# A change to a kernel

A Trainium2 kernel in raw Bass. Each change is traced through the code before it is run; then its result is given, and at the end why.

## The inputs

From the reference program:

~~~python
kernel_name = 'mk_prb_d1_jaxref_r8_7a434a'
_drawn_inputs = setup_inputs
def setup_inputs(seed: int=0):
    np.random.seed(seed)
    _w = jnp.asarray
    def _L0_attn_setup():
        import jax, jax.numpy as jnp
        import numpy as np
        B, N, D = (8, 128, 512)
        H = 8
        HEAD_DIM = D // H
        E = HEAD_DIM // H
        key = jax.random.key(seed)
        ks = jax.random.split(key, 7)
        s = 0.02
        return {'x': jax.random.normal(ks[0], (B, N, D), dtype=jnp.float32), 'Wqk_w': jax.random.normal(ks[1], (2 * HEAD_DIM, D), dtype=jnp.float32) * s, 'Wqk_b': jnp.zeros((2 * HEAD_DIM,), dtype=jnp.float32), 'Wv_w': jax.random.normal(ks[2], (HEAD_DIM, D), dtype=jnp.float32) * s, 'Wv_b': jnp.zeros((HEAD_DIM,), dtype=jnp.float32), 'Wo_w': jax.random.normal(ks[3], (D, HEAD_DIM), dtype=jnp.float32) * s, 'Wo_b': jnp.zeros((D,), dtype=jnp.float32)}
    _L0_attn_in = _L0_attn_setup()
    def _L0_ffn_setup():
        import jax, jax.numpy as jnp
        import numpy as np
        TOP_K = 2
        key = jax.random.key(seed)
        k0, k1, k2 = jax.random.split(key, 3)
        B, S, D, H, E = (4, 256, 512, 512, 8)
        sc = 1.0 / np.sqrt(D).astype(np.float32)
        x = jax.random.normal(k0, (B, S, D), dtype=jnp.float32)
        W_gate = jax.random.normal(k1, (D, E), dtype=jnp.float32) * sc
        b_gate = jnp.zeros((E,), dtype=jnp.float32)
        W_e = jax.random.normal(k2, (E, D, H), dtype=jnp.float32) * sc
        b_e = jnp.zeros((E, H), dtype=jnp.float32)
        return {'x': x, 'W_gate': W_gate, 'b_gate': b_gate, 'W_e': W_e, 'b_e': b_e}
    _L0_ffn_in = _L0_ffn_setup()
    _d = {'L0_attn_x': _L0_attn_in['x'], 'L0_attn_Wqk_w': _L0_attn_in['Wqk_w'], 'L0_attn_Wqk_b': _L0_attn_in['Wqk_b'], 'L0_attn_Wv_w': _L0_attn_in['Wv_w'], 'L0_attn_Wv_b': _L0_attn_in['Wv_b'], 'L0_attn_Wo_w': _L0_attn_in['Wo_w'], 'L0_attn_Wo_b': _L0_attn_in['Wo_b'], 'L0_ffn_W_gate': _L0_ffn_in['W_gate'], 'L0_ffn_b_gate': _L0_ffn_in['b_gate'], 'L0_ffn_W_e': _L0_ffn_in['W_e'], 'L0_ffn_b_e': _L0_ffn_in['b_e']}
    _x0 = _d['L0_attn_x']
    _d['L0_attn_x'] = jax.random.normal(jax.random.fold_in(jax.random.key(seed), 1), (4, 512, 512), dtype=_x0.dtype)
    del _x0
    return _d
def setup_inputs(seed=0):
    import zlib
    import numpy as np
    out = dict(_drawn_inputs(seed))
    spreads = {'L0_attn_Wqk_b': (0.0, 0.8),
     'L0_attn_Wv_b': (0.0, 0.8),
     'L0_attn_Wo_b': (0.0, 0.1),
     'L0_ffn_b_gate': (0.0, 0.1),
     'L0_ffn_b_e': (0.0, 0.1)}
    factors = {'L0_attn_Wqk_w': 8.0, 'L0_attn_Wv_w': 8.0, 'L0_attn_Wo_w': 8.0}
    for name, (base, spread) in spreads.items():
        noise = np.random.default_rng([zlib.crc32(name.encode()), seed]).standard_normal(out[name].shape)
        drawn = base * np.exp(spread * noise) if base else spread * noise
        out[name] = jnp.asarray(drawn.astype(out[name].dtype))
    for name, factor in factors.items():
        out[name] = (out[name] * factor).astype(out[name].dtype)
    return out
~~~

## The kernel

This version passes the check below. Parts that the changes do not touch are left out, as marked.

~~~python
from contextlib import ExitStack
import concourse.bass as bass
from concourse import mybir
F32 = mybir.dt.float32
F32R = mybir.dt.float32r
BF16 = mybir.dt.bfloat16
F16 = mybir.dt.float16
I32 = mybir.dt.int32
U32 = mybir.dt.uint32
ALU = mybir.AluOpType
ACT = mybir.ActivationFunctionType
AX = mybir.AxisListType
P = 128
B, N, D = 4, 512, 512
T = B * N
NT = T // P
KC = D // P
H, HE = 8, 8
HD = H * HE
G = 2
HG = H // G
NE, F = 8, 512
QT = N // P
NS = (2 * T + NE * (P - 1)) // P
NSE = NS + NS % 2
NF = 8
NC = 2 * NT
EPS = 1e-5
BY_128 = 1.5 * 2.0 ** 30
VC = HE + 1
V0 = 2 * HD
GC = V0 + H * VC
PW = GC + NE
RI = 6
RW = 5
RING = 3
GROUPS = ((0, 2), (2, 4), (4, 6), (6, 8), (8, 12), (12, 16))
RX = 14
XF = 12
LATE = 4
NW = 2 * LATE
SCALES_AT = {0: 4, 2: 5}
SPLIT_STEP = dict(zip((5, 7, 9, 11, 13, 15), range(NW - 2)))
W_STEP = {0: 0, 1: 1, 3: 2, 5: 3, 7: 4, 9: 5, 11: 6, 12: 7}
LATE_STEP = {13: (LATE,), 14: (LATE + 1,), 15: (LATE + 2, LATE + 3)}
TOPS_AT = {8: (0,), **{i: (2 * i - 17, 2 * i - 16) for i in range(9, NT)}}
AFTER = NE - 1
K_LAY, Q_LAY = (0, 1, 1, 1), (0, 2, 0, 2)
FREE_0, FREE_1 = NT, 2 * NT
SCORES_AT = 5, 21
FIRST_UNIT_AT = NS - 2
assert SCORES_AT[0] + H * QT // 2 <= SCORES_AT[1] and SCORES_AT[1] + H * QT // 2 <= FIRST_UNIT_AT
TURNED_AT = {(0, 1): ("max", 1, 1), (0, 5): ("k", 3, 0), (0, 7): ("q", 3, 0), (1, 0): ("max", 2, 0), (1, 1): ("k", 3, 1), (1, 4): ("q", 3, 1), (2, 0): ("max", 2, 1), (2, 7): ("max", 3, 0), (3, 3): ("max", 3, 1)}
OUT_AT = (("o", 1), ("turn", 3), ("out", 5), ("out", 5), ("out", 7), ("out", 7))
LAST_OUT_AT = (("o", 2), ("turn", 3), ("out", 4), ("out", 4), ("out", 6), ("out", 7))
TURNS_AT = {18: ("k", 1), 20: ("q", 1), 32: ("k", 2), 34: ("q", 2)}
SCORES_IN = (0, 0, 2, 2, 2, 2, 1, 2, 1, 2, 1, 0, 1, 1, 2, 1, 2, 0, 2, 0, 1, 2, 0, 2, 1, 1, 1, 1, 2, 0, 1, 1, 1, 2, 2, 0, 2, 1, 2, 2, 2, 1, 1, 1, 0, 2, 0, 2, 1, 2, 1, 2, 0, 0, 0, 0, 0, 0, 0, 0, 0, 0, 0, 0)
FREE_AT = {e: (2 * T + (e + 1) * (P - 1)) // P for e in (3, 4, 5)}
BY_ROWS = [(b, g) for b in range(B - 1) for g in range(G)]
def attention_and_experts(nc, x, wqk, bqk, wv, bv, wo, bo, wg, bg, we, be, out):
    x_rows = x.rearrange("b n d -> (b n) d")
    out_rows = out.rearrange("b n d -> (b n) d")
    xn_dram = nc.dram_tensor("xn_rows", (T, D), F32).ap()
    y_dram = nc.dram_tensor("expert_rows", (NS * P, F), F32).ap()
    ctx = ExitStack()
    with ctx:
        def sb(name, shape, dt, where=ctx):
            return where.enter_context(nc.sbuf_tensor(name, shape, dt))
        def sem(name):
            return ctx.enter_context(nc.semaphore(name))
        ident = sb("ident", [P, P], F32)
        ones = sb("ones", [P, P], BF16)
        const_era = ExitStack()
        before = sb("before", [P, P], BF16, const_era)
        ramp = sb("ramp", [P, P], F32, const_era)
        lower = sb("lower", [P, NE, NE], F32, const_era)
        const_era.close()
        max_rows = sb("max_rows", [2 * QT * HG, G, P], F32R)
        eps_t = sb("eps_t", [P, 1], F32)
        bias_o = sb("bias_o", [P, D], F32)
        wo_hi = sb("wo_hi", [P, D], F32R)
        wo_lo = sb("wo_lo", [P, D], F32R)
        proj = sb("proj", [P, NT, PW], F32)
        slots_i = sb("slots_i", [P, 2, NT], I32)
        gather_i = sb("gather_i", [P, NS], I32)
        expert_i = sb("expert_i", [P, NS], I32)
        row_mid = sb("row_mid", [P, 4, D], F32)
        chosen_era = ExitStack()
        top_v = sb("top_v", [P, NT, 8], F32, chosen_era)
        top_i = sb("top_i", [P, NT, 8], U32, chosen_era)
        stats = sb("stats", [P, 4, 6], F32, chosen_era)
        mv = sb("mv", [P, NT, 2], F32, chosen_era)
        small = sb("small", [P, 8, NT], F32, chosen_era)
        chosen_era.close()
        v_first_0 = sb("v_first_0", [P, HG, 2 * VC], F32)
        v_second_0 = sb("v_second_0", [P, QT, HG, 2 * VC], F32)
        max_cols = sb("max_cols", [P, G, 2, QT, HG], F32)
        sb("chosen_gap", [P, 2 * NT * 8 + 4 * 6 + NT * 2 + 8 * NT - (1 + QT) * HG * 2 * VC - 2 * H * QT], F32)
        row_max = sb("row_max", [P, 2, H, QT], F32)
        rows_era = ExitStack()
        row_in = sb("row_in", [P, RI, D], F32, rows_era)
        rows_era.close()
        rout = ExitStack()
        hot_tile = sb("hot_tile", [P, NC // 2, NF, 2], F16, rout)
        hot_val = sb("hot_val", [P, NC // 2, NF, 2], F16, rout)
        slot_p = sb("slot_p", [P, 2, NT, NE], F32, rout)
        pick = sb("pick", [P, 2, NT, NE], F32, rout)
        mask = sb("mask", [P, NT + 1, NE], BF16, rout)
        mask_last = sb("mask_last", [P, 1, NE], BF16, rout)
        tri = sb("tri", [P, NE, NE], F32, rout)
        rout_gap = sb("rout_gap", [P, 3 * D - 2 * NC // 2 * NF - 4 * NT * NE - (NT + 2) * NE // 2 - NE * NE], F32, rout)
        ecol = sb("ecol", [P, 4, NE], F32, rout)
        te_cmp = sb("te_cmp", [P, NS, NE], F32, rout)
        te_f = sb("te_f", [P, NS], F32, rout)
        slot_q = sb("slot_q", [P, 2, NC], F16, rout)
        hot_tile_2 = sb("hot_tile_2", [P, NC // 2, NSE - NF, 2], F16, rout)
        hot_val_2 = sb("hot_val_2", [P, NC // 2, NSE - NF, 2], F16, rout)
        rout.close()
        sb("row_in_place", [P, RI, D], F32)
        turned_era = ExitStack()
        t_hi = sb("t_hi", [P, 2, D], F32R, turned_era)
        t_lo = sb("t_lo", [P, 2, D], F32R, turned_era)
        turned_era.close()
        hot_row = sb("hot_row", [P, NC // 2, P, 2], F16)
        sub = ExitStack()
        ramp_i = sb("ramp_i", [P, P], I32, sub)
        ramp_2 = sb("ramp_2", [P, P, 2], F16, sub)
        token_2 = sb("token_2", [P, 2, NT], F16, sub)
        token_i = sb("token_i", [P, 2, NT], I32, sub)
        wp_hi = sb("wp_hi", [P, KC, PW], F32R, sub)
        wp_lo = sb("wp_lo", [P, KC, PW], F32R, sub)
        bias_p = sb("bias_p", [P, PW], F32, sub)
        sub.close()
        lay_0 = sb("lay_0", [P, QT, G * P], F32)
        k_t0 = sb("k_t0", [P, G, N], F32R)
        q_t0 = sb("q_t0", [P, G, N], F32R)
        era = ExitStack()
        bias_e = sb("bias_e", [P, NE, F], F32, era)
        w_split = sb("w_split", [P, NE, 2, KC, F], F32R, era)
        era.close()
        res = sb("res", [P, 4, D], F32)
        o_sum = sb("o_sum", [P, 2, N], F32)
        o_tok = sb("o_tok", [P, QT, P], F32)
        o_exact = sb("o_exact", [P, QT, HD], F32)
        o_inv = sb("o_inv", [P, QT, HG, G], F32)
        sb("bias_gap", [P, NE * F - 4 * D - 2 * N - QT * P - QT * HD - QT * H], F32)
        lay_1 = sb("lay_1", [P, QT, G * P], F32)
        lay_2 = sb("lay_2", [P, QT, G * P], F32)
        k_t1 = sb("k_t1", [P, G, N], F32R)
        q_t1 = sb("q_t1", [P, G, N], F32R)
        k_t2 = sb("k_t2", [P, G, N], F32R)
        q_t2 = sb("q_t2", [P, G, N], F32R)
        probs = sb("probs", [P, 2, HG, N], F32)
        k_t3 = sb("k_t3", [P, G, N], F32R)
        q_t3 = sb("q_t3", [P, G, N], F32R)
        o_t = sb("o_t", [P, N], F32R)
        acc = sb("acc", [P, NT, D], F32)
        v_first = sb("v_first", [P, B - 2, HG, 2 * VC], F32)
        v_second = sb("v_second", [P, NT - 2 * QT, HG, 2 * VC], F32)
        lay = [lay_0, lay_1, lay_2]
        k_t = [k_t0, k_t1, k_t2, k_t3]
        q_t = [q_t0, q_t1, q_t2, q_t3]
        ps_l = ctx.enter_context(nc.psum_tensor("ps_l", [P, 4, 512], F32))
        ps_r = ctx.enter_context(nc.psum_tensor("ps_r", [P, RING, 512], F32))
        ps_o = ctx.enter_context(nc.psum_tensor("ps_o", [P, 512], F32))
        ps_y, ps_t = ps_l[:, 0:2, :], ps_l[:, 2:4, :]
        weights_in = sem("weights_in")
        gate_in = sem("gate_in")
        wo_in = sem("wo_in")
        bias_o_in = sem("bias_o_in")
        biases_in = sem("biases_in")
        bias_spread = sem("bias_spread")
        bias_kept = sem("bias_kept")
        gate_turned = sem("gate_turned")
        wo_turned = sem("wo_turned")
        wo_split = sem("wo_split")
        wo_doubled = sem("wo_doubled")
        consts_ready = sem("consts_ready")
        pool_step = sem("pool_step")
        dve_step = sem("dve_step")
        weights_turned = sem("weights_turned")
        weights_split = sem("weights_split")
        sums_ready = sem("sums_ready")
        x_in = [sem(f"x_in{s}") for s in range(RX)]
        xn_out = [sem(f"xn_out{s}") for s in range(4)]
        var_ready = sem("var_ready")
        root_ready = sem("root_ready")
        norm_ready = sem("norm_ready")
        xn_made = sem("xn_made")
        turned = sem("turned")
        hi_made = sem("hi_made")
        lo_made = sem("lo_made")
        projected = sem("projected")
        proj_kept = sem("proj_kept")
        w_in = [sem(f"w_in{s}") for s in range(RW)]
        late_in = [sem(f"late_in{s}") for s in range(NE - LATE)]
        w_hi_made = sem("w_hi_made")
        w_lo_made = sem("w_lo_made")
        bias_e_in = [sem(f"bias_e_in{k}") for k in range(2)]
        mask_ready = sem("mask_ready")
        ramp_ready = sem("ramp_ready")
        counted = sem("counted")
        experts_known = sem("experts_known")
        hot_ready = sem("hot_ready")
        pairs_ready = sem("pairs_ready")
        values_hot = sem("values_hot")
        tokens_found = sem("tokens_found")
        gather_ready = sem("gather_ready")
        rows_in = [sem(f"rows_in{s}") for s in range(RI)]
        rows_turned = sem("rows_turned")
        rows_hi = sem("rows_hi")
        rows_lo = sem("rows_lo")
        half_turned = sem("half_turned")
        half_hi = sem("half_hi")
        half_lo = sem("half_lo")
        y_made = sem("y_made")
        y_biased = sem("y_biased")
        y_done = sem("y_done")
        y_out = [sem(f"y_out{s}") for s in range(4)]
        k_laid = [sem(f"k_laid{b}") for b in range(B)]
        q_laid = [sem(f"q_laid{b}") for b in range(B)]
        misc_filled = sem("misc_filled")
        freed_by_act = sem("freed_by_act")
        freed_by_dve = sem("freed_by_dve")
        scores_ready = sem("scores_ready")
        max_laid = sem("max_laid")
        max_moved = sem("max_moved")
        logits_ready = sem("logits_ready")
        exp_done = sem("exp_done")
        pv_done = sem("pv_done")
        values_wide = sem("values_wide")
        o_kept = sem("o_kept")
        o_laid = sem("o_laid")
        acc_in = [sem(f"acc_in{i}") for i in range(NT)]
# ... lines 235 to 240 left out
        def first_values(b):
            return v_first[:, b - 1] if b else v_first_0[:]
        def second_values(b):
            return v_second[:, QT * (b - 1):QT * b] if b else v_second_0[:]
        def unit_jobs(b, u):
            jobs = [TURNED_AT[b, u]] if (b, u) in TURNED_AT else []
            parts = [0]
            for kind, at in (() if b == 0 else LAST_OUT_AT if b == B - 1 else OUT_AT):
                if at == u:
                    jobs.append((kind, b - 1, parts[0] if kind == "out" else 0))
                parts[0] += kind == "out"
            if (b, u) == (B - 1, 2 * HG - 2):
                jobs.append(("o", b, 0))
            return jobs
        def tile_jobs(n):
            if n in TURNS_AT:
                kind, b = TURNS_AT[n]
                return [(kind, b, g) for g in range(G)]
            return {14: [("max", 0, 0)], 22: [("max", 0, 1)], 30: [("max", 1, 0)],
                    FIRST_UNIT_AT: [("first", 0, j) for j in range(HG)]}.get(n, [])
        def batch_scores(b, first, count):
            return [("score", b, HG * (a // (HG * QT)) + a % HG, a // HG % QT) for a in range(first, first + count)]
        def tile_scores(n):
            for b in range(2):
                k = n - SCORES_AT[b]
                if 0 <= k < H * QT // 2 and k % 2 == 0:
                    return batch_scores(b, 2 * k, HG)
            return []
        def tile_maxima(n):
            for b in range(2):
                k = n - SCORES_AT[b]
                if 0 <= k < H * QT // 2:
                    return batch_scores(b, 2 * k, 2)
            return []
        def spread_scores():
            halves = [[] for t in range(2 * 2 * HG * B)]
            left = [("score", b, g * HG + j, i) for b in range(2, B) for g in range(G) for i in range(QT) for j in range(HG)]
            for t, count in enumerate(SCORES_IN):
                for _ in range(count):
                    taken = [item[2] % HG for item in halves[t]] + [2 * (t % 2), 2 * (t % 2) + 1]
                    item = [item for item in left if item[2] % HG not in taken][0]
                    left.remove(item)
                    halves[t].append(item)
            return halves
        half_scores = spread_scores()
        TAIL = ("o", 0), ("o", 1), ("turn", 0), ("out", 0), ("turn", 1), ("out", 1), ("out", 2), ("out", 3), ("out", 4)
        LAST = 2 * HG * B - 1
        query_halves = [slice(N // 2 * part, N // 2 * (part + 1)) for part in range(2)]
        ring = [("k", 0, 0), ("k", 0, 1), ("q", 0, 0), ("q", 0, 1)]
        for n in range(NS):
            ring += tile_scores(n) + tile_jobs(n)
        for b in range(B):
            for u in range(2 * HG):
                t = 2 * (2 * HG * b + u)
                ring += half_scores[t] + unit_jobs(b, u) + half_scores[t + 1]
        in_tiles = 4 + sum(len(tile_scores(n) + tile_jobs(n)) for n in range(NS))
        last_jobs = [job for u in range(HG, 2 * HG) for job in unit_jobs(B - 1, u)]
        in_bank = {item: n % (RING + 1) if n < in_tiles else (n - in_tiles) % RING for n, item in enumerate(ring)}
        in_bank |= {job: n % (RING - 1) for n, job in enumerate(last_jobs)}
        user_before = {item: [other for other in ring[:n] if in_bank[other] == in_bank[item]][-1:] for n, item in enumerate(ring)}
        KEPT = ("k", "q", "max", "turn", "first")
        score_no = {item: n for n, item in enumerate(item for item in ring if item[0] == "score")}
        misc_no = {item: n for n, item in enumerate(item for item in ring if item[0] != "score")}
        act_no = {item: n for n, item in enumerate(item for item in ring if item[0] in KEPT)}
        dve_no = {item: n for n, item in enumerate(item for item in ring if item[0] not in KEPT)}
        group_scores = {(b, g): [item for item in ring if item[0] == "score" and item[1] == b and item[2] // HG == g] for b in range(B) for g in range(G)}
        def ring_bank(item):
            return ps_r[:, in_bank[item], :] if in_bank[item] < RING else ps_o[:]
        def wait_kept(eng, item):
            if item[0] in KEPT:
                eng.wait_ge(freed_by_act, act_no[item] + 1)
            else:
                eng.wait_ge(freed_by_dve, dve_no[item] + 1)
        def wait_bank(eng, item):
            for other in user_before[item]:
                wait_kept(eng, other)
        def wait_moved(eng, b, g):
            eng.wait_ge(max_moved, 16 * 2 * QT * (G * b + g + 1))
        def wait_filled(eng, job):
            eng.wait_ge(misc_filled, misc_no[job] + 1)
        def wait_tail(eng, kind, part):
            eng.wait_ge(misc_filled, len(misc_no) + TAIL.index((kind, part)) + 1)
        first_half_2 = ps_r[:, in_bank[ring[0]], 0:D // 2]
        def logit_pair(half):
            return (ps_t, ps_y)[half]
        def last_sums(part):
            return (ps_o[:], ps_r[:, RING - 1, :])[part]
        def tail_bank(i):
            return (ps_l[:, 2, :], ps_r[:, 2, :], ps_o[:], ps_l[:, 3, :], ps_r[:, 0, :])[i]
        def v_columns(ap):
            return ap[:, :, V0:GC].rearrange("p c (h e) -> p c h e", e=VC)
        ramp_ps, lower_ps = ps_t[:, 0, 0:NSE], ps_t[:, 0, NE * NE:2 * NE * NE].rearrange("p (e f) -> p e f", e=NE)
        pairs_ps, tokens_ps = ps_t[:, 0, P:2 * P], ps_t[:, 0, 3 * P + 2 * NC:3 * P + 3 * NC]
        ramp_pairs = pairs_ps.bitcast(F16).rearrange("p (c k) -> p c k", k=2)
        token_pairs = tokens_ps[:, 0:NC // 2].bitcast(F16).rearrange("p (j k) -> p j k", k=2)
        place = ps_t[:, 0, 2 * P:2 * P + NT * NE].rearrange("p (i e) -> p i e", e=NE)
        slot_f = ps_t[:, 0, 3 * P:3 * P + NC].rearrange("p (r i) -> p r i", r=2)
        assert NSE <= NE * NE and 2 * NE * NE <= P and NT * NE <= P and T <= 2 ** 11 and (NT - 2) % 2 == 0
        slot_t = ps_t[:, 0, 3 * P + NC:3 * P + 2 * NC].rearrange("p (r i) -> p r i", r=2)
        wp_ps = ps_r[:, 0:2, :].rearrange("p a (c n) -> p (a c) n", c=2)[:, :, 0:3 * HD]
        def x_buf(i):
            at = i % RX
            if at < RI:
                return row_in[:, at, :]
            return w_split[:, NE - 1, (at - RI) // KC, (at - RI) % KC, :].bitcast(F32)
        def x_landed(eng, i):
            eng.wait_ge(x_in[i % RX], 16 * (i // RX + 1))
        gate_ps = ps_y[:, 0, 0:KC * NE]
        gate_t = gate_ps.rearrange("p (e c) -> p c e", c=KC)
        wo_ps = ps_t[:, 1, :].rearrange("k (c p) -> k c p", c=KC)
        bias_ps = ps_y[:, 1, 0:PW]
        gate_raw = w_split[0:KC, NE - 2, 1, 0:2, :].bitcast(F32).rearrange("c a n -> c (a n)")
        bias_row = w_split[0:1, NE - 2, 1, 2, 0:PW].bitcast(F32)
        one_row = w_split[0:1, NE - 2, 1, 3, 0:P].bitcast(F32)
        def by_columns(w):
            return w[:].rearrange("k (p c) -> k c p", c=KC)
        def weight_buf(n):
            return w_split[:, NE - 2, 0, n, :].bitcast(F32)
        def norm_group(i):
            return [first <= i < end for first, end in GROUPS].index(True)
        def lay_out(eng, step, steps, b, which):
            s, first, hi_at, lo_at, laid = ((0, 0.0, (2, 10), 18, q_laid[b]) if which == "q" else
                                            (1, 1.0, (2, 18), 10, k_laid[b]))
            exact = proj[:, QT * b:QT * (b + 1), 0:2 * HD].rearrange("p i (h e s) -> p i h e s", e=HE, s=2)[:, :, :, :, s]
            heads = lay[(Q_LAY if which == "q" else K_LAY)[b]][:].rearrange("p i (h c) -> p i h c", c=32)
            for at in hi_at:
                eng.tensor_copy(heads[:, :, :, at:at + HE].bitcast(F32R), exact).then_inc(step, 1)
            eng.memset(heads[:, :, :, 0:2], first).then_inc(step, 1)
            steps[0] += 3
            eng.wait_ge(step, steps[0])
            eng.tensor_tensor(heads[:, :, :, lo_at:lo_at + HE], exact, heads[:, :, :, hi_at[0]:hi_at[0] + HE],
                              ALU.subtract).then_inc(laid, 1)
        block = ctx.enter_context(nc.Block())
        @block.sync
        def _(sp):
            def load_x(i):
                if i >= RX:
                    sp.wait_ge(xn_made, i - RX + 1)
                sp.dma_start(x_buf(i), x_rows[i * P:(i + 1) * P, :]).then_inc(x_in[i % RX], 16)
            def load_w(c):
                if c >= RW:
                    sp.wait_ge(w_hi_made, c - RW + 1)
                e, half = divmod(c, 2)
                src = we[e].rearrange("(c p) h -> p c h", p=P)[:, 2 * half:2 * half + 2, :]
                sp.dma_start(w_split[:, e, 1, 2 * half:2 * half + 2, :].bitcast(F32), src).then_inc(w_in[c % RW], 16)
            def load_late(e):
                if e == NE - 1:
                    sp.wait_ge(xn_made, RX)
                sp.dma_start(w_split[:, e, 1, :, :].bitcast(F32), we[e].rearrange("(c p) h -> p c h", p=P)).then_inc(late_in[e - LATE], 16)
            for i in range(XF):
                load_x(i)
            for i in range(NT):
                sp.wait_ge(xn_made, i + 1)
                sp.dma_start(xn_dram[i * P:(i + 1) * P, :], row_mid[:, i % 4, :]).then_inc(xn_out[i % 4], 16)
                if i + XF < NT:
                    load_x(i + XF)
                if i in W_STEP:
                    load_w(W_STEP[i])
                for e in LATE_STEP.get(i, ()):
                    load_late(e)
            def load_bias_e(k):
                es = slice(NE // 2 * k, NE // 2 * (k + 1))
                sp.dma_start(bias_e[:, es, :], be[es, :].rearrange("(a e) h -> a e h", a=1).to_broadcast([P, NE // 2, F])).then_inc(bias_e_in[k], 16)
            sp.wait_ge(projected, NT)
            sp.wait_ge(proj_kept, NT)
            load_bias_e(0)
            sp.wait_ge(rows_turned, 2)
            load_bias_e(1)
            def move_max(b, g):
                if (b, g) != (0, 0):
                    sp.wait_ge(max_moved, 16 * 2 * QT * (G * b + g))
                wait_kept(sp, ("max", b, g))
                for s in range(2):
                    for i in range(QT):
                        rows = slice((s * QT + i) * HG, (s * QT + i + 1) * HG)
                        sp.dma_start(q_t[b][s:P:32, g, i * P:(i + 1) * P].bitcast(F32), max_rows[rows, g, :].bitcast(F32)).then_inc(max_moved, 16)
            def load_acc(i):
                sp.dma_start(acc[:, i, :], x_rows[i * P:(i + 1) * P, :]).then_inc(acc_in[i], 16)
            MOVES_AT = {15: (0, 0), 23: (0, 1), 31: (1, 0)}
            ACC_AT = {FREE_AT[3] - 1: range(0, 7), FREE_AT[4] - 1: range(7, 15), FREE_AT[5] - 1: range(15, NT)}
            for n in range(NS):
                sp.wait_ge(y_done, n + 1)
                sp.dma_start(y_dram[n * P:(n + 1) * P, :], row_mid[:, n % 4, :]).then_inc(y_out[n % 4], 16)
                if n in MOVES_AT:
                    move_max(*MOVES_AT[n])
                for i in ACC_AT.get(n, ()):
                    load_acc(i)
            def store(i):
                if i < NT - QT:
                    wait_kept(sp, ("out", i // QT, i % QT))
                elif i < NT - 1:
                    sp.wait_ge(res_made, i - (NT - QT) + 1)
                else:
                    for part in range(2):
                        sp.wait_ge(last_made, part + 1)
                        cs = query_halves[part]
                        sp.dma_start(out_rows[i * P:(i + 1) * P, cs], res[:, i % 4, cs]).then_inc(res_out[i % 4], 16)
                    return
                sp.dma_start(out_rows[i * P:(i + 1) * P, :], res[:, i % 4, :]).then_inc(res_out[i % 4], 16)
            move_max(1, 1)
            move_max(2, 0)
            for i in range(NT):
                if i == QT:
                    move_max(2, 1)
                store(i)
            for s in range(4):
                sp.wait_ge(res_out[s], 16 * (NT // 4 + (s == (NT - 1) % 4)))
        @block.gpsimd
        def _(pool):
            steps = [0]
            def link(ins):
                steps[0] += 1
                ins.then_inc(pool_step, 1)
                pool.wait_ge(pool_step, steps[0])
            link(pool.memset(ident[:], 0.0))
            pool.affine_select(out=ident[:], in_=ident[:], compare_op=ALU.not_equal, fill=1.0, base=0,
                               pattern=[[-1, P]], channel_multiplier=1).then_inc(consts_ready, 1)
            pool.memset(eps_t[:], EPS).then_inc(consts_ready, 1)
            link(pool.memset(ones[:], 1.0))
            pool.affine_select(out=before[:], in_=ones[:], compare_op=ALU.is_gt, fill=0.0, base=0,
                               pattern=[[1, P]], channel_multiplier=-1).then_inc(consts_ready, 1)
            link(pool.iota(ramp_i[:], pattern=[[1, P]], base=0, channel_multiplier=0))
            pool.tensor_copy(ramp[:], ramp_i[:]).then_inc(consts_ready, 1)
            pool.iota(token_i[:], pattern=[[0, 2], [P, NT]], base=0, channel_multiplier=1).then_inc(consts_ready, 1)
            link(pool.memset(lower[:], 1.0))
            pool.affine_select(out=lower[:], in_=lower[:], compare_op=ALU.is_gt, fill=0.0, base=0,
                               pattern=[[1, NE], [-1, NE]], channel_multiplier=0).then_inc(consts_ready, 1)
            def root(g):
                ts = slice(*GROUPS[g])
                pool.wait_ge(var_ready, g + 1)
                link(pool.tensor_scalar(small[:, 0, ts], mv[:, ts, 1], EPS, None, ALU.add))
                pool.tensor_tensor(small[:, 2, ts], small[:, 0, ts], small[:, 4, ts], ALU.pow).then_inc(root_ready, 1)
            def pool_scales(g):
                ts = slice(*GROUPS[g])
                mean, d, r, a, s = mv[:, ts, 0], small[:, 0, ts], small[:, 2, ts], small[:, 1, ts], small[:, 3, ts]
                pool.wait_ge(var_ready, g + 1)
                link(pool.tensor_scalar(d, mv[:, ts, 1], EPS, None, ALU.add))
                link(pool.tensor_tensor(r, d, small[:, 4, ts], ALU.pow))
                link(pool.tensor_tensor(a, r, d, ALU.mult))
                link(pool.tensor_tensor(d, a, r, ALU.mult))
                link(pool.tensor_scalar(a, d, 0.5, -1.5, ALU.mult, ALU.add))
                link(pool.tensor_tensor(s, a, r, ALU.mult))
                pool.tensor_tensor(small[:, 6, ts], mean, s, ALU.mult).then_inc(norm_ready, 1)
                pool.tensor_scalar(small[:, 5, ts], s, -1.0, None, ALU.mult).then_inc(norm_ready, 1)
            def low_half(c):
                e, half = divmod(c, 2)
                pool.wait_ge(w_in[c % RW], 16 * (c // RW + 1))
                pool.wait_ge(w_hi_made, c + 1)
                cs = slice(2 * half, 2 * half + 2)
                pool.tensor_tensor(w_split[:, e, 1, cs, :], w_split[:, e, 1, cs, :].bitcast(F32), w_split[:, e, 0, cs, :].bitcast(F32),
                                   ALU.subtract).then_inc(w_lo_made, 1)
            for w in (wp_hi, wp_lo):
                pool.memset(v_columns(w[:])[:, :, :, HE].bitcast(F32), 0.0).then_inc(sums_ready, 1)
            pool.memset(bias_row[:, V0:GC].rearrange("p (h e) -> p h e", e=VC)[:, :, HE], float(HD) ** 0.5).then_inc(sums_ready, 1)
            pool.memset(one_row, 1.0).then_inc(sums_ready, 1)
            link(pool.memset(small[:, 4, :], -0.5))
            root(0)
            root(1)
            pool_scales(2)
            pool_scales(3)
            pool.wait_ge(wo_in, 16)
            pool.tensor_copy(weight_buf(2).rearrange("p (c r k) -> p c r k", c=KC, r=2),
                             weight_buf(3)[:, 0:KC * HD].rearrange("p (c k) -> p c k", c=KC).unsqueeze(2).to_broadcast([P, KC, 2, HD])).then_inc(wo_doubled, 1)
            pool.wait_ge(consts_ready, 6)
            pool.tensor_copy(ramp_2[:], ramp[:].unsqueeze(2).to_broadcast([P, P, 2])).then_inc(pairs_ready, 1)
            pool.tensor_copy(token_2[:], token_i[:]).then_inc(pairs_ready, 1)
            for c in range(NW - 1):
                if c in SCALES_AT:
                    pool_scales(SCALES_AT[c])
                low_half(c)
            pool.wait_ge(projected, NT)
            pool.wait_ge(proj_kept, NT)
            pool.wait_ge(ramp_ready, 4)
            link(pool.memset(lay_0[:], 0.0))
            lay_out(pool, pool_step, steps, 0, "k")
            low_half(NW - 1)
            wait_filled(pool, ("k", 0, 1))
            lay_out(pool, pool_step, steps, 0, "q")
            for s in range(4):
                pool.wait_ge(xn_out[s], 16 * NT // 4)
            pool.wait_ge(xn_made, NT)
            pool.wait_ge(gather_ready, 1)
            def gather(n):
                if n >= RI:
                    pool.wait_ge(rows_turned, n - RI + 1)
                pool.indirect_dma_start(row_in[:, n % RI, :], None, xn_dram,
                                        bass.IndirectOffsetOnAxis(ap=gather_i[:, n:n + 1], axis=0)).then_inc(rows_in[n % RI], 16)
            for n in range(RI):
                if n == 3:
                    pool.wait_ge(experts_known, 1)
                    pool.wait_ge(gather_ready, 2)
                gather(n)
            pool.wait_ge(half_bias, 1)
            def widen(b):
                tiles = slice(QT * b, QT * (b + 1))
                heads = proj[:, tiles, V0:GC].rearrange("p i (g j e) -> p i g j e", g=G, e=VC)
                pool.tensor_copy(first_values(b)[:, :, 0:VC], heads[:, 0, 0]).then_inc(values_wide, 1)
                pool.tensor_copy(second_values(b)[:, :, :, VC:2 * VC], heads[:, :, 1]).then_inc(values_wide, 1)
            for n in range(NS):
                if n == 10:
                    pool.memset(v_first_0[:, :, VC:2 * VC], 0.0).then_inc(values_wide, 1)
                    pool.memset(v_second_0[:, :, :, 0:VC], 0.0).then_inc(values_wide, 1)
                    widen(0)
                pool.wait_ge(y_relu, n + 1)
                pool.tensor_tensor(row_mid[:, n % 4, :], row_mid[:, n % 4, :], bias_o[:], ALU.add).then_inc(y_done, 1)
                if n + RI < NS:
                    gather(n + RI)
                if n == FREE_0 - 1:
                    pool.wait_ge(y_made, FREE_0)
                    link(pool.memset(lay_1[:], 0.0))
                    lay_out(pool, pool_step, steps, 1, "k")
                if n == FREE_0:
                    link(pool.memset(lay_2[:], 0.0))
                    lay_out(pool, pool_step, steps, 1, "q")
                if n == 23:
                    wait_filled(pool, ("k", 1, 1))
                    lay_out(pool, pool_step, steps, 2, "k")
                if n == 26:
                    wait_filled(pool, ("q", 0, 1))
                    lay_out(pool, pool_step, steps, 2, "q")
                if n == 36:
                    wait_filled(pool, ("k", 2, 1))
                    lay_out(pool, pool_step, steps, 3, "k")
            wait_filled(pool, ("q", 1, 1))
            lay_out(pool, pool_step, steps, 3, "q")
            pool.wait_ge(y_made, NS)
            pool.memset(v_first[:, :, :, VC:2 * VC], 0.0).then_inc(values_wide, 1)
            pool.memset(v_second[:, :, :, 0:VC], 0.0).then_inc(values_wide, 1)
            widen(1)
            for s in range(4):
                pool.wait_ge(y_out[s], 16 * ((NS - s + 3) // 4))
            def add_rows(i, r):
                if r == 0:
                    pool.wait_ge(acc_in[i], 16)
                else:
                    pool.wait_ge(y_added[i], 16)
                pool.indirect_dma_start(acc[:, i, :], None, y_dram,
                                        bass.IndirectOffsetOnAxis(ap=slots_i[:, r, i:i + 1], axis=0),
                                        compute_op=ALU.add).then_inc(y_added[i], 16)
            for i in range(NT + 2):
                if i == 6:
                    widen(2)
                if i < NT:
                    add_rows(i, 0)
                if i >= 2:
                    add_rows(i - 2, 1)
        @block.scalar
        def _(act):
            def row(ap):
                return ap.rearrange("(a d) -> a d", a=1).to_broadcast([P, ap.shape[0]])
            act.dma_start(weight_buf(0), wqk).then_inc(weights_in, 16)
            act.dma_start(weight_buf(1)[0:HD], wv).then_inc(weights_in, 16)
            act.dma_start(gate_raw, wg.rearrange("(c p) e -> c (p e)", p=P)).then_inc(gate_in, 16)
            act.wait_ge(consts_ready, 2)
            act.activation(small[:, 7, 0:1], eps_t[:], ACT.Exp)
            def one(ap):
                return ap.rearrange("(a d) -> a d", a=1)
            act.dma_start(bias_row[:, 0:2 * HD], one(bqk)).then_inc(biases_in, 16)
            act.dma_start(bias_row[:, V0:GC].rearrange("p (h e) -> p h e", e=VC)[:, :, 0:HE], one(bv).rearrange("a (h e) -> a h e", e=HE)).then_inc(biases_in, 16)
            act.dma_start(bias_row[:, GC:PW], one(bg)).then_inc(biases_in, 16)
            act.dma_start(weight_buf(3)[:, 0:KC * HD], wo.rearrange("(p c) k -> p (c k)", c=KC)).then_inc(wo_in, 16)
            def split_w(c):
                e, half = divmod(c, 2)
                if c < NW:
                    act.wait_ge(w_in[c % RW], 16 * (c // RW + 1))
                else:
                    act.wait_ge(late_in[e - LATE], 16)
                act.activation(w_split[:, e, 0, 2 * half:2 * half + 2, :], w_split[:, e, 1, 2 * half:2 * half + 2, :].bitcast(F32),
                               ACT.Copy).then_inc(w_hi_made, 1)
            def hi(i):
                act.wait_ge(turned, i + 1)
                if i >= 2:
                    act.wait_ge(projected, i - 1)
                act.activation(t_hi[:, i % 2, :], ps_t[:, i % 2, :], ACT.Copy).then_inc(hi_made, 1)
            def projection_halves():
                act.wait_ge(weights_turned, 1)
                act.activation(wp_hi[:, :, 0:V0], wp_ps[:, :, 0:V0], ACT.Copy).then_inc(weights_split, 1)
                act.activation(v_columns(wp_hi[:])[:, :, :, 0:HE], wp_ps[:, :, V0:3 * HD].rearrange("p c (h e) -> p c h e", e=HE),
                               ACT.Copy).then_inc(weights_split, 1)
# ... lines 620 to 657 left out
            def rows_high(n):
                if n == 0:
                    act.wait_ge(half_turned, 1)
                    act.activation(t_hi[:, 0, 0:D // 2], ps_t[:, 0, 0:D // 2], ACT.Copy).then_inc(half_hi, 1)
                    act.wait_ge(rows_turned, 1)
                    act.activation(t_hi[:, 0, D // 2:D], first_half_2, ACT.Copy).then_inc(rows_hi, 1)
                    return
                act.wait_ge(rows_turned, n + 1)
                if n >= 2:
                    act.wait_ge(y_made, n - 1)
                act.activation(t_hi[:, n % 2, :], ps_t[:, n % 2, :], ACT.Copy).then_inc(rows_hi, 1)
            def relu(n):
                act.wait_ge(y_biased, n + 1)
                act.activation(row_mid[:, n % 4, :], row_mid[:, n % 4, :], ACT.Relu, scale=0.5).then_inc(y_relu, 1)
            def keep(kind, b, g):
# ... lines 673 to 678 left out
                if kind == "k":
                    if b == 2:
                        act.wait_ge(y_made, FREE_1)
                    dst = k_t[b][:, g, :]
                elif kind == "q" or kind == "max" and (b, g) not in BY_ROWS:
                    dst = q_t[b][:, g, :]
                elif kind == "max":
                    if b >= 1:
                        wait_moved(act, b - 1, g)
# ... lines 688 to 694 left out
            def exponentials(n, half):
                act.wait_ge(logits_ready, 2 * n + half - 1)
                if n == 1:
                    act.wait_ge(y_made, NS)
                if half == 0 and n >= 2:
                    act.wait_ge(pv_done, n - 1)
                for cs in query_halves if (n, half) == (LAST, 1) else [slice(0, N)]:
                    act.activation(probs[:, n % 2, 2 * half:2 * half + 2, cs], logit_pair(half)[:, :, cs], ACT.Exp).then_inc(exp_done, 1)
# ... lines 703 to 719 left out
            def keep_o(units):
                act.wait_ge(pv_done, units)
                b = (units - 1) // (2 * HG)
                if b >= 1:
                    wait_filled(act, ("o", b - 1, 0))
                act.activation(o_sum[:, 0, :], ps_o[:], ACT.Copy).then_inc(o_kept, 1)
# ... lines 726 to 750 left out
        def _(dve):
            steps = [0]
            def link(ins):
                steps[0] += 1
                ins.then_inc(dve_step, 1)
                dve.wait_ge(dve_step, steps[0])
            def moments(i):
                x_landed(dve, i)
                link(dve.bn_stats(stats[:, i % 4, :], x_buf(i)))
                dve.bn_aggr(mv[:, i, :], stats[:, i % 4, :]).then_inc(dve_step, 1)
                steps[0] += 1
            def variance(g):
                ts = slice(*GROUPS[g])
                dve.wait_ge(dve_step, steps[0])
                dve.tensor_scalar(ps_o[:, ts], mv[:, ts, 1], EPS, None, ALU.add).then_inc(var_ready, 1)
            ENDS = {end - 1 for first, end in GROUPS[2:]}
            def later_moments(i):
                x_landed(dve, i)
                link(dve.bn_stats(stats[:, i % 4, :], x_buf(i)))
                dve.bn_aggr(mv[:, i, :], stats[:, i % 4, :]).then_inc(var_ready if i in ENDS else dve_step, 1)
                steps[0] += i not in ENDS
            def scales(g):
                ts = slice(*GROUPS[g])
                r, mean = small[:, 2, ts], mv[:, ts, 0]
                d, a, c, s = (ps_o[:, k * NT:(k + 1) * NT][:, ts] for k in range(4))
                dve.wait_ge(var_ready, g + 1)
                dve.wait_ge(root_ready, g + 1)
                link(dve.scalar_tensor_tensor(out=a, in0=r, scalar=-0.5, in1=d, op0=ALU.mult, op1=ALU.mult))
                link(dve.scalar_tensor_tensor(out=c, in0=r, scalar=1.0, in1=a, op0=ALU.mult, op1=ALU.mult))
                link(dve.scalar_tensor_tensor(out=s, in0=c, scalar=1.5, in1=r, op0=ALU.add, op1=ALU.mult))
                dve.scalar_tensor_tensor(out=small[:, 6, ts], in0=mean, scalar=-1.0, in1=s,
                                         op0=ALU.mult, op1=ALU.mult).then_inc(norm_ready, 1)
                dve.tensor_copy(small[:, 5, ts], s).then_inc(norm_ready, 1)
            def low(i):
                dve.wait_ge(hi_made, i + 1)
                if i >= 2:
                    dve.wait_ge(projected, i - 1)
                dve.tensor_tensor(t_lo[:, i % 2, :], ps_t[:, i % 2, :], t_hi[:, i % 2, :].bitcast(F32),
                                  ALU.subtract).then_inc(lo_made, 1)
            def keep_proj(i):
                dve.wait_ge(projected, i + 1)
                if i == 0:
                    dve.wait_ge(bias_kept, 1)
                dve.tensor_tensor(proj[:, i, :], ps_y[:, i % 2, 0:PW], bias_p[:], ALU.add).then_inc(proj_kept, 1)
            def top(i):
                dve.wait_ge(proj_kept, i + 1)
                logits = proj[:, i, GC:PW]
                link(dve.max(top_v[:, i, :], logits))
                dve.max_index(top_i[:, i, :], top_v[:, i, :], logits).then_inc(dve_step, 1)
                steps[0] += 1
# ... lines 801 to 828 left out
            def choose(first, end, chosen):
                ts = slice(first, end)
                dve.wait_ge(dve_step, steps[0])
                link(dve.tensor_copy(top_f[:, :, ts], top_i[:, ts, 0:2].rearrange("p i r -> p r i")))
                link(dve.tensor_tensor(pick[:, :, ts], ramp[:, 0:NE].unsqueeze(1).unsqueeze(1).to_broadcast([P, 2, end - first, NE]),
                                       top_f[:, :, ts].unsqueeze(3).to_broadcast([P, 2, end - first, NE]), ALU.is_equal))
                dve.tensor_reduce(chosen, pick[:, :, ts].rearrange("p r i e -> p i e r"), AX.X, ALU.max).then_inc(mask_ready, 1)
            dve.wait_ge(consts_ready, 6)
            dve.memset(mask[:, NT - 1:NT + 1, :], 0.0).then_inc(mask_ready, 1)
# ... lines 838 to 855 left out
            def tiles_hot(hot, first, end):
                return dve.tensor_tensor(hot[:], ramp_pairs[:, first:end, :].unsqueeze(1).to_broadcast([P, NC // 2, end - first, 2]),
                                         tiles.unsqueeze(2).to_broadcast([P, NC // 2, end - first, 2]), ALU.is_equal)
            def tokens_hot(val, hot, count):
                return dve.tensor_tensor(val[:], hot[:], token_pairs.unsqueeze(2).to_broadcast([P, NC // 2, count, 2]), ALU.mult)
# ... lines 861 to 881 left out
            def late_low(c):
                e, half = divmod(c, 2)
                dve.wait_ge(late_in[e - LATE], 16)
                dve.wait_ge(w_hi_made, c + 1)
                cs = slice(2 * half, 2 * half + 2)
                dve.tensor_tensor(w_split[:, e, 1, cs, :], w_split[:, e, 1, cs, :].bitcast(F32), w_split[:, e, 0, cs, :].bitcast(F32),
                                  ALU.subtract).then_inc(w_lo_made, 1)
# ... lines 889 to 892 left out
            def rows_low(n):
                if n == 0:
                    dve.wait_ge(half_hi, 1)
                    dve.tensor_tensor(t_lo[:, 0, 0:D // 2], ps_t[:, 0, 0:D // 2], t_hi[:, 0, 0:D // 2].bitcast(F32),
                                      ALU.subtract).then_inc(half_lo, 1)
                    dve.wait_ge(rows_hi, 1)
                    dve.tensor_tensor(t_lo[:, 0, D // 2:D], first_half_2, t_hi[:, 0, D // 2:D].bitcast(F32),
                                      ALU.subtract).then_inc(rows_lo, 1)
                    return
                dve.wait_ge(rows_hi, n + 1)
                dve.tensor_tensor(t_lo[:, n % 2, :], ps_t[:, n % 2, :], t_hi[:, n % 2, :].bitcast(F32),
                                  ALU.subtract).then_inc(rows_lo, 1)
            late_low(NW)
            dve.wait_ge(experts_known, 1)
            def maximum(item):
                kind, b, h, i = item
                dve.wait_ge(scores_ready, score_no[item] + 1)
                if b >= 2 and item == group_scores[b, 0][0]:
                    dve.wait_ge(max_laid, 2 * (b - 1))
                dve.tensor_reduce(row_max[:, b % 2, h, i:i + 1], ring_bank(item), AX.X, ALU.max).then_inc(freed_by_dve, 1)
            def lay_max(b, g):
                wait_kept(dve, group_scores[b, g][-1])
                mx = row_max[:, b % 2, HG * g:HG * (g + 1), :].rearrange("p h i -> p i h")
                if (b, g) in BY_ROWS:
                    if b >= 1:
                        wait_filled(dve, ("max", b - 1, g))
                    high, rest = max_cols[:, g, 0], max_cols[:, g, 1]
                else:
# ... lines 921 to 947 left out
            def lay_sums(bank, ts):
                count = ts.stop - ts.start
                sums = bank.rearrange("p (i j c) -> p i j c", j=HG, c=32)[:, ts, :, 0:G * VC].rearrange("p i j (g e) -> p i j g e", g=G)
                exact = o_exact[:, ts].rearrange("p i (g j e) -> p i g j e", g=G, e=HE)
                link(dve.reciprocal(o_inv[:, ts], sums[:, :, :, :, HE]))
                link(dve.tensor_tensor(exact[:, :, 0], sums[:, :, :, 0, 0:HE],
                                       o_inv[:, ts, :, 0].unsqueeze(3).to_broadcast([P, count, HG, HE]), ALU.mult))
                return dve.tensor_tensor(exact[:, :, 1], sums[:, :, :, 1, 0:HE],
                                         o_inv[:, ts, :, 1].unsqueeze(3).to_broadcast([P, count, HG, HE]), ALU.mult)
            def lay_both(b):
                job = ("o", b, 0)
                wait_filled(dve, job)
                if b >= 1:
                    wait_filled(dve, ("turn", b - 1, 0))
                lay_sums(ring_bank(job), slice(0, QT)).then_inc(freed_by_dve, 1)
                wait_kept(dve, job)
                link(dve.tensor_copy(o_tok[:, :, 0:HD].bitcast(F32R), o_exact[:]))
                dve.tensor_tensor(o_tok[:, :, HD:2 * HD], o_exact[:], o_tok[:, :, 0:HD], ALU.subtract).then_inc(o_laid, 1)
# ... lines 966 to 979 left out
            def result(b, i):
                n = QT * b + i
                job = ("out", b, i)
                dve.wait_ge(y_added[n], 32)
                if n >= 4:
                    dve.wait_ge(res_out[n % 4], 16 * (n // 4))
                wait_filled(dve, job)
                dve.tensor_tensor(res[:, n % 4, :], ring_bank(job), acc[:, n, :], ALU.add).then_inc(freed_by_dve, 1)
            def serve(jobs):
                for kind, b, g in jobs:
                    if kind == "o":
                        if b < B - 1:
                            lay_both(b)
                        else:
                            lay_o(b, g)
                    elif kind == "out":
                        result(b, g)
# ... lines 997 to 1026 left out
        def _(pe):
            def unread_ones(count):
                for _ in range(count):
                    pe.matmul(ps_r[:, 2, :], ones[:], ones[:].unsqueeze(1).to_broadcast([P, KC, P]), start=True, stop=True)
# ... lines 1031 to 1045 left out
            def turn(i):
                pe.wait_ge(xn_made, i + 1)
                if i >= 2:
                    pe.wait_ge(lo_made, i - 1)
                for c in range(KC):
                    mm = pe.transpose(ps_t[:, i % 2, c * P:(c + 1) * P], row_mid[:, i % 4, c * P:(c + 1) * P], ident[:])
                mm.then_inc(turned, 1)
# ... lines 1053 to 1074 left out
            def fill(kind, b, g):
                job = (kind, b, g)
                wait_bank(pe, job)
                bank = ring_bank(job)
                if (b, g) in BY_ROWS and kind == "max":
                    pe.wait_ge(max_laid, 2 * b + g + 1)
                    mm = pe.transpose(bank[0:2 * QT * HG, 0:P], max_cols[:, g].rearrange("p s i j -> p (s i j)"), ident[:])
                elif kind in ("k", "q", "max"):
                    if kind == "k":
                        pe.wait_ge(k_laid[b], 1)
# ... lines 1085 to 1105 left out
            def scores(item):
                kind, b, h, i = item
                g, rows = h // HG, slice(32 * (h % HG), 32 * (h % HG) + 32)
                if item == group_scores[b, g][0]:
                    wait_kept(pe, ("k", b, g))
                    wait_kept(pe, ("q", b, g))
                wait_bank(pe, item)
                pe.matmul(ring_bank(item), q_t[b][rows, g, i * P:(i + 1) * P], k_t[b][rows, g, :], start=True, stop=True).then_inc(scores_ready, 1)
            def first_logits(job):
                rows = slice(32 * job[2], 32 * job[2] + 32)
                wait_moved(pe, 0, 0)
                wait_bank(pe, job)
                pe.matmul(ring_bank(job), k_t[0][rows, 0, 0:P], q_t[0][rows, 0, :], start=True, stop=True).then_inc(misc_filled, 1)
            def logits(b, u, half):
# ... lines 1120 to 1127 left out
                if kt == 0 and half == 0:
                    if (b, g) in BY_ROWS:
                        wait_moved(pe, b, g)
                    else:
                        wait_kept(pe, ("max", b, g))
                for k in range(2):
                    j = 2 * half + k
# ... lines 1135 to 1168 left out
            def last_rows(part):
                pe.wait_ge(y_added[NT - 1], 32)
                pe.wait_ge(exp_done, 2 * LAST - 1)
                cs = query_halves[part]
                pe.matmul(tail_bank(QT - 1 + part)[:, cs], ident[:], acc[:, NT - 1, cs], start=True, stop=False)
            def unread(count, columns=D, bank=ps_r[:, 2, :]):
                for _ in range(count):
                    pe.matmul(bank[:, 0:columns], ones[:], ones[:].unsqueeze(1).to_broadcast([P, columns // P, P]), start=True, stop=True)
# ... lines 1177 to 1197 left out
            def list_tokens(hot, first, end):
                for c in range(NC):
                    g, r, k = c // 4, c // 2 % 2, c % 2
                    if first == 0 and c % 4 == 0:
                        pe.wait_ge(hot_ready, g + 1)
                    j = r * NT // 2 + g
                    mm = pe.matmul(ps_y[:, 1, first:end], hot_row[:, j, :, k], hot[:, j, :, k], start=(c == 0), stop=(c == NC - 1))
                mm.then_inc(tokens_found, 1)
# ... lines 1206 to 1230 left out
            for n in range(NS):
                last = max(1, min(n, NE - 1))
                e = pe.value_load(expert_i[0:1, n:n + 1], min_val=0, max_val=last)
                if 0 < n < NS - 1:
# ... lines 1235 to 1316 left out
_INS = ['L0_attn_x', 'L0_attn_Wqk_w', 'L0_attn_Wqk_b', 'L0_attn_Wv_w', 'L0_attn_Wv_b', 'L0_attn_Wo_w', 'L0_attn_Wo_b',
        'L0_ffn_W_gate', 'L0_ffn_b_gate', 'L0_ffn_W_e', 'L0_ffn_b_e']
_OUTS = [((B, N, D), 'float32')]
def kernel(**inputs):
# ... lines 1321 to 1326 left out
    for name in _INS:
        a = _np.ascontiguousarray(inputs[name])
        arrays[f"in_{name}_dram"] = a
        args.append(nc.dram_tensor(f"in_{name}_dram", a.shape, _mybir.dt.from_np(a.dtype), kind="ExternalInput").ap())
    for i, (shape, dtype) in enumerate(_OUTS):
        dt = _mybir.dt.from_np(_np.dtype(dtype))
        args.append(nc.dram_tensor(f"out_{i}_dram", shape, dt, kind="ExternalOutput").ap())
# ... lines 1334 to 1337 left out
~~~

## The check

Each version is built for the chip and then run in the instruction-level simulator with its race detector on. The run must end, and the outputs must be finite and agree with the reference within bounds. A version can fail by a data race, a semaphore race, a deadlock, NaN or inf, wrong values, a read of memory that it has not written, or a refusal by the build. The simulator fills memory that was never written with NaN and refuses most reads of bytes that still belong to an earlier tile.

## Change 1, to the kernel above

~~~diff
--- before.py
+++ after.py
@@ -50,13 +50,13 @@
 SCORES_AT = 5, 21
 FIRST_UNIT_AT = NS - 2
 assert SCORES_AT[0] + H * QT // 2 <= SCORES_AT[1] and SCORES_AT[1] + H * QT // 2 <= FIRST_UNIT_AT
-TURNED_AT = {(0, 1): ("max", 1, 1), (0, 5): ("k", 3, 0), (0, 7): ("q", 3, 0), (1, 0): ("max", 2, 0), (1, 1): ("k", 3, 1), (1, 4): ("q", 3, 1), (2, 0): ("max", 2, 1), (2, 7): ("max", 3, 0), (3, 3): ("max", 3, 1)}
+TURNED_AT = {(0, 1): ("max", 1, 1), (0, 5): ("k", 3, 0), (0, 7): ("q", 3, 0), (1, 0): ("max", 2, 0), (1, 1): ("k", 3, 1), (1, 4): ("q", 3, 1), (1, 6): ("max", 2, 1), (2, 4): ("max", 3, 0), (3, 3): ("max", 3, 1)}
 OUT_AT = (("o", 1), ("turn", 3), ("out", 5), ("out", 5), ("out", 7), ("out", 7))
 LAST_OUT_AT = (("o", 2), ("turn", 3), ("out", 4), ("out", 4), ("out", 6), ("out", 7))
 TURNS_AT = {18: ("k", 1), 20: ("q", 1), 32: ("k", 2), 34: ("q", 2)}
 SCORES_IN = (0, 0, 2, 2, 2, 2, 1, 2, 1, 2, 1, 0, 1, 1, 2, 1, 2, 0, 2, 0, 1, 2, 0, 2, 1, 1, 1, 1, 2, 0, 1, 1, 1, 2, 2, 0, 2, 1, 2, 2, 2, 1, 1, 1, 0, 2, 0, 2, 1, 2, 1, 2, 0, 0, 0, 0, 0, 0, 0, 0, 0, 0, 0, 0)
 FREE_AT = {e: (2 * T + (e + 1) * (P - 1)) // P for e in (3, 4, 5)}
-BY_ROWS = [(b, g) for b in range(B - 1) for g in range(G)]
+BY_ROWS = [(b, g) for b in range(B - 1) for g in range(G)] + [(B - 1, 0)]
 def attention_and_experts(nc, x, wqk, bqk, wv, bv, wo, bo, wg, bg, we, be, out):
     x_rows = x.rearrange("b n d -> (b n) d")
     out_rows = out.rearrange("b n d -> (b n) d")
@@ -440,8 +440,10 @@
             move_max(1, 1)
             move_max(2, 0)
             for i in range(NT):
+                if i == 2:
+                    move_max(2, 1)
                 if i == QT:
-                    move_max(2, 1)
+                    move_max(3, 0)
                 store(i)
             for s in range(4):
                 sp.wait_ge(res_out[s], 16 * (NT // 4 + (s == (NT - 1) % 4)))
~~~

### Trace

1. The diff by hunk.
   - `TURNED_AT`: ("max", 2, 1) goes from unit (2, 0) to (1, 6), and ("max", 3, 0) from (2, 7) to (2, 4). This reorders `ring`, and with it `in_bank` and `misc_no`.
   - `BY_ROWS`: gains (3, 0). That job now uses `max_cols`, `max_rows` and the `max_moved` DMAs into `q_t3`.
   - Sync: `move_max(2, 1)` comes before store(2) instead of store(4), and `move_max(3, 0)` comes before store(4).

2. Do the `max_moved` counts still agree? The moves run (0,0), (0,1), (1,0), (1,1), (2,0), (2,1), (3,0). Each is 2*QT = 8 DMAs of 16, so 128. `move_max(3, 0)` first waits for 16*8*6 = 768, the total after six moves. `wait_moved(pe, 3, 0)` asks for 896, the total after seven. Each move waits for all earlier ones, so this count closes.

3. Can the sync queue block itself? store(0) and store(1) wait for the "out" jobs (0,0) and (0,1), which sit at unit (1, 5). `move_max(2, 1)` then waits for the job at (1, 6). store(2) and store(3) wait for unit (1, 7), and `move_max(3, 0)` for unit (2, 4). Result n=4, at (2, 5), needs only `res_out[0]` >= 16 from store(0). The sync order itself is consistent.

4. Are the scores of each group complete before its "max" job? `half_scores[t]` is filled by `spread_scores`, where `taken` holds 2*(t%2) and 2*(t%2)+1. Even t therefore takes only heads with j in {2, 3}, and odd t only j in {0, 1}. Each parity takes its items in list order. A group has 16 scores, 8 per parity, in the order (2,0), (2,1), (3,0), (3,1).

5. Even t, running totals: t=2:2, 4:4, 6:5, 8:6, 10:7, 12:8, 14:10, 16:12, 18:14, 20:15, 24:16, 26:17, 28:19, 30:20, 32:21, 34:23, 36:25. Odd t: 3:2, 5:4, 7:6, 9:8, 13:9, 15:10, 21:12, 23:14, 25:15, 27:16, 31:17, 33:19, 37:20, 39:22, 41:23, 43:24, 45:26, 47:28, 49:30, 51:32. The odd total of 32 is half of the 64 scores, so the reading of `SCORES_IN` agrees.

6. Group (2, 1) needs 16 of each parity: even at t=24, odd at t=27. Its job at (1, 6) has t = 2*(8+6) = 28, and the ring puts it after `half_scores[28]`. All its scores come first, so this move closes.

7. Group (3, 0) needs 24 of each parity. Even reaches 25 at t=36, but odd has 22 at t=39, 23 at t=41 and 24 only at t=43. The job at (2, 4) has t = 2*(16+4) = 40, and `ring += half_scores[t] + unit_jobs(b, u) + half_scores[t + 1]` puts it between halves 40 and 41. Two scores of group (3, 0) come after their own "max" job. The old place (2, 7), t=46, was after t=43.

8. Who waits for whom there? For a "max" job in `BY_ROWS`, `fill` does `pe.wait_ge(max_laid, 2 * b + g + 1)`, which is 7. The seventh laying is group (3, 0)'s. `maximum` waits for 2*(b-1) at the first score of batches 2 and 3, which agrees with one increment per group. `lay_max(3, 0)` begins with `wait_kept(dve, group_scores[b, g][-1])`, the score in half 43. That needs `maximum` of the item, which waits for `scores_ready` at `score_no[item] + 1`. TensorE issues that matmul after the fill at (2, 4). The cycle is PE fill, `max_laid`, the half-43 maximum, `scores_ready`, PE.

9. Could the engine pass the wait? The Trainium skill on TensorE allows LDWEIGHTS to be pulled ahead, but matmuls start and complete in program order, and a wait in the stream blocks what follows. The loop that calls `fill` and `scores` per unit is left out. The ring, which gives the bank and semaphore numbers, places the job at half 40. Even if it were called at the end of unit (2, 4), after half 41, the score of half 43 in unit (2, 5) would still be missing.

10. Remaining places. `max_cols` and `max_rows` have no batch index and are reused: `lay_max` waits for `wait_filled(("max", 2, 0))` and `keep` for `wait_moved(2, 0)`, so reuse is guarded. The moves write `q_t3` rows s::32, which (3, 0)'s scores read, but only after the maxima. These do not come first.

11. Weighing: the sync order and counts hold, and the (2, 1) move is sound. The (3, 0) "max" job stands ahead of two scores on which its maxima depend, and no schedule breaks that cycle. The forecast is a deadlock of TensorE and VectorE around unit (2, 4), with the other queues stopping behind them.

Verdict before the run: it deadlocks (chance of passing: 3 in 100).

### Result

The version deadlocked.

~~~text
DeadlockException: Deadlock detected!
simulate(): machine quiescent with 37 timeline(s) still parked — deadlock:
  core 0 I-1427: parked on SemWait { wait: SyncWait { sync_type: semaphore, id: 193, ant_name: Some("misc_filled"), wait_mode: sem_ge_imm, wait_value: Some(35), wait_reg: None }, receive_overhead_ns: 4 }
  core 0 I-286: parked on SemWait { wait: SyncWait { sync_type: semaphore, id: 194, ant_name: Some("freed_by_act"), wait_mode: sem_ge_imm, wait_value: Some(29), wait_reg: None }, receive_overhead_ns: 0 }
  core 0 I-2913: parked on SemWait { wait: SyncWait { sync_type: semaphore, id: 196, ant_name: Some("scores_ready"), wait_mode: sem_ge_imm, wait_value: Some(116), wait_reg: None }, receive_overhead_ns: 7 }
  core 0 I-7214: parked on SemWait { wait: SyncWait { sync_type: semaphore, id: 197, ant_name: Some("max_laid"), wait_mode: sem_ge_imm, wait_value: Some(7), wait_reg: None }, receive_overhead_ns: 29 }
[cut]
~~~

## Trying a fix

Steps 7 and 8 found it. TensorE's fill is parked on `max_laid` 7, VectorE's maximum on `scores_ready` 116, a score of half 41. ScalarE's `misc_filled` 35 and sync's `freed_by_act` 29 await ("max", 3, 0). Unit (2, 6), after half 44, is the earliest place past half 43.

~~~diff
--- before.py
+++ after.py
@@ -51,5 +51,5 @@
 FIRST_UNIT_AT = NS - 2
 assert SCORES_AT[0] + H * QT // 2 <= SCORES_AT[1] and SCORES_AT[1] + H * QT // 2 <= FIRST_UNIT_AT
-TURNED_AT = {(0, 1): ("max", 1, 1), (0, 5): ("k", 3, 0), (0, 7): ("q", 3, 0), (1, 0): ("max", 2, 0), (1, 1): ("k", 3, 1), (1, 4): ("q", 3, 1), (1, 6): ("max", 2, 1), (2, 4): ("max", 3, 0), (3, 3): ("max", 3, 1)}
+TURNED_AT = {(0, 1): ("max", 1, 1), (0, 5): ("k", 3, 0), (0, 7): ("q", 3, 0), (1, 0): ("max", 2, 0), (1, 1): ("k", 3, 1), (1, 4): ("q", 3, 1), (1, 6): ("max", 2, 1), (2, 6): ("max", 3, 0), (3, 3): ("max", 3, 1)}
 OUT_AT = (("o", 1), ("turn", 3), ("out", 5), ("out", 5), ("out", 7), ("out", 7))
 LAST_OUT_AT = (("o", 2), ("turn", 3), ("out", 4), ("out", 4), ("out", 6), ("out", 7))
~~~

All 16 scores of group (3, 0) now precede its fill, with the same one-half gap as (2, 1), whose scores end at half 27 before its job after half 28. `move_max(3, 0)` can finish before unit (3, 0), and store(4) is needed only by result 8 at (3, 4). Bank numbers shift, but `user_before` follows them. The left-out lines of `lay_max` and `logits` remain the risk for (3, 0); a pass is likely. Chance of passing: 86 in 100.

The patched version passed the check.

The run confirms that group (3, 0)'s fill can wait at (2, 6) without a cycle; it was not run on a chip. The patch cures the order and keeps the other hunks, giving up two of the three units by which this job moved earlier. As for "needed only by result 8", sync's closing `res_out` wait counts store(4) too. The forecast left `lay_max` and `logits` open. ("max", 3, 1), after half 54, already follows half 51.

## Why change 1 failed

The rule comes from the code: in the order in which TensorE issues `ring`, a "max" fill must follow every score that its maxima need. Before the change, unit (2, 7) put the job after half 46, past the group's last score in half 43.

A chip would hang too: the waits are circular, and the Trainium skill's TensorE page keeps matmuls in program order.

The trace in hindsight. Step 7 decided it, with its count of the odd halves, and step 8 gave the cycle. The message refines step 8: the first missing score is the one in half 41, ahead of the half-43 score that ends the group. Step 9 rested on left-out loop lines; the 64 scores of batches 0 and 1 and the 51 through half 40 make 115 before the fill, and the wait for the next one confirms the ring placement before half 41. The counts of step 2 (768 and 896) recompute. The early `move_max(2, 1)` before store(2), cleared in step 3, and its job at (1, 6), cleared in step 6, both stand in the patched version, which passes.

To carry over. When a job that waits for a reduction over several matmuls is moved earlier in one engine's issue order, count the matmuls issued before its new place against every one the reduction needs, separately for each class the schedule deals out.
